# A change to a kernel

A Trainium2 kernel in Tile for eight cores. Each change is traced through the code before it is run; then its result is given, and at the end why.

## The inputs

From the reference program:

~~~python
kernel_name = 'mk_prb_d1_jaxref_r8_7a5701'
~~~

The reference program's inputs, by name, type and shape, before any split over the cores:

~~~text
L0_attn_x: bfloat16 [16, 512, 128]
L0_attn_Wqkv: bfloat16 [128, 384]
L0_attn_bqkv: bfloat16 [384]
L0_attn_Wout: bfloat16 [128, 128]
L0_attn_bout: bfloat16 [128]
L0_ffn_router_w1: bfloat16 [128, 128]
L0_ffn_router_w2: bfloat16 [128, 16]
L0_ffn_w1: bfloat16 [16, 128, 256]
L0_ffn_w2: bfloat16 [16, 128, 256]
L0_ffn_w3: bfloat16 [16, 256, 128]
~~~

## The kernel

This version passes the check below.

~~~python
from contextlib import ExitStack
import ml_dtypes
import numpy as np
import concourse.bass as bass
from concourse import mybir
BF = mybir.dt.bfloat16
F32 = mybir.dt.float32
F16 = mybir.dt.float16
U32 = mybir.dt.uint32
ACT = mybir.ActivationFunctionType
ALU = mybir.AluOpType
AX = mybir.AxisListType
PSUM = bass.MemoryType.PSUM
def input_shard_spec():
    return {"L0_attn_x": (("core_a", "core_b", "hbm"), None, None)}
def _rope_table():
    theta = 10000.0 ** (-np.arange(0, 8, 2, dtype=np.float32) / 8)
    freqs = np.arange(512, dtype=np.float32)[:, None] * theta[None, :]
    emb = np.concatenate([np.sin(freqs), np.cos(freqs)], axis=-1)
    both = np.stack([emb / np.sqrt(8.0), emb], axis=1).astype(np.float32)
    return np.ascontiguousarray(both.reshape(128, 4, 2, 8))
def kernel(tc, ins, outs):
    nc = tc.nc
    x, out = ins["L0_attn_x"], outs[0]
    wqkv, bqkv = ins["L0_attn_Wqkv"], ins["L0_attn_bqkv"]
    wout, bout = ins["L0_attn_Wout"], ins["L0_attn_bout"]
    rw1, rw2 = ins["L0_ffn_router_w1"], ins["L0_ffn_router_w2"]
    w1, w2, w3 = ins["L0_ffn_w1"], ins["L0_ffn_w2"], ins["L0_ffn_w3"]
    d_rope = nc.inline_tensor(_rope_table(), name="rope")
    d_id32 = nc.inline_tensor(np.eye(128, dtype=np.float32), name="id32")
    d_id16 = nc.inline_tensor(np.eye(128).astype(ml_dtypes.bfloat16), name="id16")
    d_iotap = nc.inline_tensor(
        (np.arange(128)[:, None] + 128 * np.arange(4)[None, :]).astype(np.float32), name="iotap")
    d_top = nc.dram_tensor("top_scratch", [2, 64, 32], F32)
    d_iota = nc.inline_tensor(
        np.broadcast_to(np.arange(512), (128, 512)).astype(np.float16).copy(), name="iota")
    d_topi = nc.dram_tensor("topi_scratch", [64, 32], F16)
    d_zero = nc.inline_tensor(np.zeros((128, 512), dtype=ml_dtypes.bfloat16), name="zeros")
    with ExitStack() as es:
        const = es.enter_context(tc.tile_pool(name="const", bufs=1))
        work = es.enter_context(tc.tile_pool(name="work", bufs=2))
        ps_s = es.enter_context(tc.tile_pool(name="ps_s", bufs=2, space=PSUM))
        ps_t = es.enter_context(tc.tile_pool(name="ps_t", bufs=3, space=PSUM))
        ps_v = es.enter_context(tc.tile_pool(name="ps_v", bufs=1, space=PSUM))
        man = es.enter_context(tc.manual_schedule(engines={
            mybir.EngineType.PE, mybir.EngineType.Activation, mybir.EngineType.DVE,
            mybir.EngineType.Pool, mybir.EngineType.SP}))
        x_sb = const.tile([128, 8, 128], BF, name="x_sb")
        xr = x[:, :, :].rearrange("b (p t) d -> p b t d", t=4)
        w_hi = const.tile([128, 384], BF, name="w_hi")
        bias = const.tile([128, 384], BF, name="bias")
        rope = const.tile([128, 4, 2, 8], F32, name="rope_sb")
        id32 = const.tile([128, 128], F32, name="id32_sb")
        id16 = const.tile([128, 128], BF, name="id16_sb")
        nc.vector.memset(bias[:], 0.0)
        nc.sync.dma_start(out=x_sb[:, 0:4, :], in_=xr[:, 0])
        nc.scalar.dma_start(out=w_hi[:], in_=wqkv[:, :])
        nc.scalar.dma_start(out=bias[0:1, :], in_=bqkv[:].unsqueeze(0))
        nc.sync.dma_start(out=id32[:], in_=d_id32[:, :])
        nc.scalar.dma_start(out=rope[:], in_=d_rope[:, :, :, :])
        nc.sync.dma_start(out=id16[:], in_=d_id16[:, :])
        nc.sync.dma_start(out=x_sb[:, 4:8, :], in_=xr[:, 1])
        rw1_b = const.tile([128, 128], BF, name="rw1_b")
        nc.sync.dma_start(out=rw1_b[:], in_=rw1[:, :])
        rw2_b = const.tile([128, 16], BF, name="rw2_b")
        nc.sync.dma_start(out=rw2_b[:], in_=rw2[:, :])
        iotap = const.tile([128, 4], F32, name="iotap_sb")
        nc.sync.dma_start(out=iotap[:], in_=d_iotap[:, :])
        wo_sb = const.tile([128, 128], BF, name="wo_sb")
        nc.sync.dma_start(out=wo_sb[:], in_=wout[:, :])
        bo_sb = const.tile([128, 128], BF, name="bo_sb")
        nc.sync.dma_start(out=bo_sb[:], in_=bout[:].partition_broadcast(128))
        iota = const.tile([128, 512], F16, name="iota_sb")
        nc.sync.dma_start(out=iota[:], in_=d_iota[:, :])
        kz = [const.tile([128, 4, 4, 512], BF, name=f"kz{b}") for b in range(2)]
        def kz_zero(b):
            nc.sync.dma_start(out=kz[b][:].rearrange("p a g k -> p (a g) k"),
                              in_=d_zero[:, :].unsqueeze(1).to_broadcast([128, 16, 512]))
        def kz_fill(b):
            for g in range(4):
                r = slice(32 * g, 32 * g + 32)
                nc.sync.dma_start(out=kz[b][r, :, g, :], in_=kT[b][r, :, :])
        kz_zero(0)
        w1_sb = const.tile([128, 16, 256], BF, name="w1_sb")
        w2_sb = const.tile([128, 16, 256], BF, name="w2_sb")
        w3_sb = const.tile([128, 16, 2, 128], BF, name="w3_sb")
        warm = const.tile([128, 384], BF, name="warm")
        nc.vector.memset(warm[:], 0.0)
        ones = const.tile([128, 128], BF, name="ones")
        nc.vector.memset(ones[:], 1.0)
        dumA = const.tile([128, 1], F32, name="dumA")
        eps = const.tile([128, 1], F32, name="eps")
        nc.vector.memset(eps[:], 1e-5)
        nc.scalar.activation(dumA[:], ones[:, 0:1], ACT.Sqrt)
        qaug = [const.tile([128, 4, 16, 32], BF, name=f"qaug{b}") for b in range(2)]
        kaug = [const.tile([128, 4, 16, 32], BF, name=f"kaug{b}") for b in range(2)]
        vaug = [const.tile([128, 4, 16, 32], BF, name=f"vaug{b}") for b in range(2)]
        def pads(b):
            nc.gpsimd.memset(qaug[b][:, :, :, 24:32], 0.0)
            nc.gpsimd.memset(kaug[b][:, :, :, 24:32], 1.0)
            nc.gpsimd.memset(vaug[b][:, :, :, 8:32], 1.0)
        pads(0)
        def warmup(n):
            pw = ps_v.tile([128, 512], F32, name="p_w", tag="v")
            for _ in range(n):
                nc.tensor.matmul(pw[:, 0:384], lhsT=warm[:, 0:128], rhs=warm[:, 0:384],
                                 start=True, stop=True)
        warmup(14)
        w_rot = const.tile([128, 256], BF, name="w_rot")
        def rotate(src, dst):
            s3 = src[:, 0:256].rearrange("p (h d) -> p h d", d=8)
            d3 = dst[:, 0:256].rearrange("p (h d) -> p h d", d=8)
            nc.gpsimd.tensor_scalar(d3[:, :, 0:4], s3[:, :, 1::2], -1.0, None, ALU.mult)
            nc.gpsimd.tensor_copy(d3[:, :, 4:8], s3[:, :, 0::2])
        rotate(w_hi, w_rot)
        rotate(bias[0:1, :], bias[32:33, :])
        stats = const.tile([128, 8, 6], F32, name="stats")
        mv = const.tile([128, 8, 2], F32, name="mv")
        rstd = const.tile([128, 8], F32, name="rstd")
        ve = const.tile([128, 8], F32, name="ve")
        mhalf = const.tile([128, 4], F32, name="mhalf")
        nc.vector.memset(mhalf[:], -0.5)
        xn = const.tile([128, 8, 128], F32, name="xn")
        xnb = const.tile([128, 8, 128], BF, name="xnb")
        xres = const.tile([128, 8, 128], F32, name="xres")
        def ln_stats(b):
            s = slice(4 * b, 4 * b + 4)
            for t in range(4 * b, 4 * b + 4):
                nc.vector.bn_stats(stats[:, t, :], x_sb[:, t, :])
            for t in range(4 * b, 4 * b + 4):
                nc.vector.bn_aggr(mv[:, t, :], stats[:, t, :])
        def ln_rstd(b):
            s = slice(4 * b, 4 * b + 4)
            if b == 0:
                nc.scalar.activation(ve[:, s], mv[:, s, 1], ACT.Sqrt, bias=eps[:])
                nc.vector.reciprocal(rstd[:, s], ve[:, s])
                nc.scalar.activation(dumA[:], ones[:, 0:1], ACT.Exp)
            else:
                nc.gpsimd.tensor_scalar(ve[:, s], mv[:, s, 1], 1e-5, None, ALU.add)
                nc.gpsimd.tensor_tensor(rstd[:, s], ve[:, s], mhalf[:], ALU.pow)
        def ln_apply(b, eng):
            for t in range(4 * b, 4 * b + 4):
                eng.tensor_scalar(xn[:, t, :], x_sb[:, t, :], mv[:, t, 0:1],
                                  rstd[:, t:t + 1], ALU.subtract, ALU.mult)
        xh = [const.tile([128, 512], BF, name=f"xh{b}") for b in range(2)]
        xl = [const.tile([128, 512], BF, name=f"xl{b}") for b in range(2)]
        qT = [const.tile([128, 4, 512], BF, name=f"qT{b}") for b in range(2)]
        kT = [const.tile([128, 4, 512], BF, name=f"kT{b}") for b in range(2)]
        def tps(name, shape=(128, 512), dt=F32):
            return ps_t.tile(list(shape), dt, name=name, tag="t")
        def sps(name):
            return ps_s.tile([128, 2, 512], F32, name=name, tag="s")
        def xpose_x(b):
            if b == 0:
                pp = [tps("p_xnT", (128, 256)) for _ in range(2)]
                for u in range(2):
                    p = pp[u]
                    for t in range(2):
                        nc.tensor.transpose(p[:, 128 * t:128 * t + 128], xn[:, 2 * u + t, :], id32[:])
                    s = slice(256 * u, 256 * u + 256)
                    nc.scalar.copy(xh[b][:, s], p[:])
                    nc.vector.tensor_tensor(xl[b][:, s], p[:], xh[b][:, s], ALU.subtract)
                warmup(3)
            else:
                p = tps("p_xnT")
                for t in range(4):
                    nc.tensor.transpose(p[:, 128 * t:128 * t + 128], xn[:, 4 + t, :], id32[:])
                xf = work.tile([128, 512], F32, name="xf", tag="f", bufs=5)
                nc.scalar.copy(xh[b][:], p[:])
                nc.scalar.copy(xf[:], p[:])
                nc.gpsimd.tensor_sub(xl[b][:], xf[:], xh[b][:])
        pq_of, tr_of = {}, {}
        def st_a(b, t):
            pq = sps("p_qkv")[:, 0, 0:384] if b == 0 else tps("p_qkv", (128, 384))[:]
            ts = slice(128 * t, 128 * t + 128)
            nc.tensor.matmul(pq, lhsT=ones[:], rhs=bias[:], start=True, stop=False)
            nc.tensor.matmul(pq, lhsT=xh[b][:, ts], rhs=w_hi[:], start=False, stop=False)
            nc.tensor.matmul(pq[:, 0:256], lhsT=xh[b][:, ts], rhs=w_rot[:], start=False, stop=False,
                             skip_group_check=True)
            nc.tensor.matmul(pq[:, 0:256], lhsT=xl[b][:, ts], rhs=w_rot[:], start=False, stop=False,
                             skip_group_check=True)
            nc.tensor.matmul(pq, lhsT=xl[b][:, ts], rhs=w_hi[:], start=False, stop=True)
            pq_of[b, t] = pq
        def st_b(b, t):
            pq = pq_of[b, t]
            tr = work.tile([128, 2, 16, 8], F32, name="trope", tag="trope")
            nc.vector.tensor_tensor(
                tr[:], pq[:, 0:256].rearrange("p (q h d) -> p q h d", q=2, d=8),
                rope[:, t, :, :].unsqueeze(2).to_broadcast([128, 2, 16, 8]), ALU.mult)
            vs = pq[:, 256:384].rearrange("p (h d) -> p h d", d=8)
            if b == 0:
                nc.scalar.copy(vaug[b][:, t, :, 0:8], vs)
            else:
                nc.vector.tensor_copy(vaug[b][:, t, :, 0:8], vs)
            tr_of[b, t] = tr
        def st_c(b, t):
            tr = tr_of[b, t]
            qa, ka = qaug[b][:, t], kaug[b][:, t]
            qd = qa[:, :, 0:16].rearrange("p n (r d) -> p n r d", d=8)
            qs = tr[:, 0].unsqueeze(2).to_broadcast([128, 16, 2, 8])
            kd = ka[:, :, 0:32].rearrange("p n (r d) -> p n r d", d=16)[:, :, :, 0:8]
            ks = tr[:, 1].unsqueeze(2).to_broadcast([128, 16, 2, 8])
            if b == 0:
                nc.vector.tensor_copy(kd, ks)
                nc.scalar.copy(qd, qs)
            else:
                nc.gpsimd.tensor_copy(kd, ks)
                nc.gpsimd.tensor_copy(qd, qs)
            nc.gpsimd.tensor_sub(ka[:, :, 8:16], tr[:, 1], ka[:, :, 0:8])
            nc.gpsimd.tensor_sub(qa[:, :, 16:24], tr[:, 0], qa[:, :, 0:8])
        def st_d(b, t, which):
            aug, dst = ((kaug[b], kT[b]), (qaug[b], qT[b]))[which]
            pt = tps("p_tr", (128, 4, 128), BF)
            for hg in range(4):
                nc.tensor.transpose(
                    pt[:, hg, :],
                    aug[:, t, 4 * hg:4 * hg + 4, :].rearrange("p n s -> p (n s)"), id16[:])
            d = dst[:, :, 128 * t:128 * t + 128]
            if b == 0 and which == 0:
                nc.vector.tensor_copy(d, pt[:])
            else:
                nc.scalar.copy(d, pt[:])
        blocks = [(b, qh, hg) for b in range(2) for qh in range(2) for hg in range(4)]
        pT_of, pv_of, oT_of, qm_of = {}, {}, {}, {}
        def smax(k, i, gp):
            b, qh, hg = blocks[k]
            qs = 256 * qh + 128 * i
            ps = sps("p_s")
            for j in range(2):
                r = slice(64 * gp + 32 * j, 64 * gp + 32 * j + 24)
                nc.tensor.matmul(ps[:, j, :], lhsT=qT[b][r, hg, qs:qs + 128],
                                 rhs=kT[b][r, hg, :], start=True, stop=True)
            h0 = 4 * hg + 2 * gp
            nc.vector.tensor_reduce(qaug[b][:, 2 * qh + i, h0:h0 + 2, 24], ps[:], AX.X, ALU.max,
                                    negate=True)
        def qmax(k):
            b, qh, hg = blocks[k]
            pm = tps("p_m", (128, 256), BF)
            for i in range(2):
                nc.tensor.transpose(
                    pm[:, 128 * i:128 * i + 128],
                    qaug[b][:, 2 * qh + i, 4 * hg:4 * hg + 4, :].rearrange("p n s -> p (n s)"), id16[:])
            qm_of[k] = work.tile([128, 256], BF, name="qm", tag="qm")
            nc.scalar.copy(qm_of[k][:], pm[:])
        attn = [const.tile([128, 4, 128], BF, name=f"attn{b}") for b in range(2)]
        def expo(k, kk, gp):
            b, qh, hg = blocks[k]
            if (kk, gp) == (0, 0):
                pT_of[k] = work.tile([128, 4, 4, 256], BF, name="pT", tag="pT")
            for g in (2 * gp, 2 * gp + 1):
                st = tps("p_st", (128, 2, 256))
                for j in range(2):
                    kt = 2 * kk + j
                    nc.tensor.matmul(st[:, j, :], lhsT=kz[b][:, hg, g, 128 * kt:128 * kt + 128],
                                     rhs=qm_of[k][:], start=True, stop=True)
                nc.scalar.activation(pT_of[k][:, g, 2 * kk:2 * kk + 2, :], st[:], ACT.Exp)
        def pvmm(k, kt):
            b, qh, hg = blocks[k]
            if kt == 0:
                pv_of[k] = ps_v.tile([128, 256], F32, name="p_pv", tag="v")
            for g in range(4):
                nc.tensor.matmul(pv_of[k][32 * g:32 * g + 32, :],
                                 lhsT=vaug[b][:, kt, 4 * hg + g, :],
                                 rhs=pT_of[k][:, g, kt, :], start=kt == 0, stop=kt == 3)
            if kt == 3:
                oT_of[k] = work.tile([128, 256], F32, name="oT", tag="oT")
                nc.scalar.copy(oT_of[k][:], pv_of[k][:])
        def onorm(k):
            b, qh, hg = blocks[k]
            po = tps("p_o", (128, 2, 4, 32))
            for i in range(2):
                nc.tensor.transpose(po[:, i].rearrange("p g s -> p (g s)"),
                                    oT_of[k][:, 128 * i:128 * i + 128], id32[:])
            rl = work.tile([128, 2, 4, 1], F32, name="rl", tag="rl")
            nc.vector.reciprocal(rl[:], po[:, :, :, 8:9])
            nc.vector.tensor_tensor(
                attn[b][:, 2 * qh:2 * qh + 2, 32 * hg:32 * hg + 32].rearrange(
                    "p i (g d) -> p i g d", d=8),
                po[:, :, :, 0:8], rl[:].to_broadcast([128, 2, 4, 8]), ALU.mult)
        NEG = -3.0e38
        logits = const.tile([64, 512], F32, name="logits")
        top = const.tile([64, 2, 32], F32, name="top")
        topi = const.tile([64, 32], F16, name="topi")
        sinfo = const.tile([128, 2, 8], F32, name="sinfo")
        irow = const.tile([128, 2, 512], F16, name="irow")
        sel = const.tile([128, 8, 512], BF, name="sel")
        selT = const.tile([128, 8, 512], BF, name="selT")
        xgT = const.tile([128, 2, 16, 32], BF, name="xgT")
        eo = const.tile([128, 8, 128], BF, name="eo")
        hT = const.tile([128, 16, 2, 2, 32], BF, name="hT")
        rw2_f = const.tile([128, 32], F32, name="rw2_f")
        hid = {}
        def router1(b):
            ph = tps("p_h")
            nc.tensor.matmul(ph[:], lhsT=rw1_b[:], rhs=xh[b][:], start=True, stop=False)
            nc.tensor.matmul(ph[:], lhsT=rw1_b[:], rhs=xl[b][:], start=False, stop=True)
            th = work.tile([128, 512], F32, name="th", tag="f", bufs=5)
            nc.scalar.activation(th[:], ph[:], ACT.Tanh, scale=0.5)
            hf = work.tile([128, 512], F32, name="xf", tag="f", bufs=5)
            nc.scalar.copy(hf[:], ph[:])
            hid[b] = work.tile([128, 512], F32, name="hid", tag="f", bufs=5)
            nc.gpsimd.tensor_mul(th[:], th[:], hf[:])
            nc.gpsimd.tensor_add(hid[b][:], th[:], hf[:])
        def router2():
            pl = tps("p_l", (64, 512))
            for b in range(2):
                nc.tensor.matmul(pl[32 * b:32 * b + 32, :], lhsT=rw2_f[:], rhs=hid[b][:],
                                 start=True, stop=True)
            nc.scalar.copy(logits[:], pl[:])
        idx = const.tile([64, 32], U32, name="idx")
        tv = const.tile([64, 32], F32, name="tv")
        nm = const.tile([64, 1], F32, name="nm")
        z = const.tile([64, 2], F32, name="z")
        ev = const.tile([64, 32], F32, name="ev")
        cur = {0: logits}
        def topk(r, part):
            s = slice(8 * r, 8 * r + 8)
            if part == 0:
                nc.vector.max(tv[:, s], cur[r][:])
                if r == 0:
                    nc.vector.tensor_scalar(nm[:], tv[:, 0:1], -1.0, None, ALU.mult)
                    junk = work.tile([64, 512], BF, name="junk", tag="junk", bufs=1)
                    nc.scalar.activation(junk[:], logits[:], ACT.Exp, bias=nm[:],
                                         accum_out=z[:, 0:1])
            elif part == 1:
                nc.vector.max_index(idx[:, s], tv[:, s], cur[r][:])
            else:
                cur[r + 1] = work.tile([64, 512], F32, name="lg", tag="f", bufs=5)
                nc.vector.match_replace(cur[r + 1][:], tv[:, s], cur[r][:], NEG)
        def topw():
            nc.scalar.activation(ev[:], tv[:], ACT.Exp, bias=nm[:], accum_out=z[:, 1:2])
            nc.gpsimd.tensor_copy(topi[:], idx[:])
            nc.gpsimd.tensor_copy(top[:, 0, :], idx[:])
            nc.sync.dma_start(out=d_topi[:, :], in_=topi[:])
            for b in range(2):
                nc.sync.dma_start(
                    out=irow[:, b, :],
                    in_=d_topi[32 * b:32 * b + 16, :].flatten().partition_broadcast(128))
        def topw2():
            den = work.tile([64, 2], F32, name="den", tag="den")
            nc.vector.scalar_tensor_tensor(den[:, 0:1], z[:, 0:1], 1e-9, z[:, 1:2],
                                           ALU.mult, ALU.add)
            nc.vector.reciprocal(den[:, 1:2], den[:, 0:1])
            nc.vector.tensor_scalar(top[:, 1, :], ev[:], den[:, 1:2], 0.5, ALU.mult, ALU.mult)
            nc.sync.dma_start(out=d_top[:, :, :].rearrange("c p s -> p c s"), in_=top[:])
            for b in range(2):
                for c in range(2):
                    nc.sync.dma_start(
                        out=sinfo[:, c, 4 * b:4 * b + 4],
                        in_=d_top[c, 32 * b:32 * b + 16, :].flatten().rearrange("(j p) -> p j", p=128),
                        allow_slow_non_contiguous=True)
        def mk_selT(b):
            for t in range(4):
                nc.gpsimd.tensor_scalar(selT[:, 4 * b + t, :], irow[:, b, :],
                                        iotap[:, t:t + 1], None, ALU.is_equal)
        def mk_sel(j):
            nc.gpsimd.tensor_scalar(sel[:, j, :], iota[:], sinfo[:, 0, j:j + 1], None,
                                    ALU.is_equal)
        def dispatch(b):
            px = tps("p_xg")
            for t in range(4):
                nc.tensor.matmul(px[:], lhsT=xnb[:, 4 * b + t, :], rhs=selT[:, 4 * b + t, :],
                                 start=t == 0, stop=t == 3)
            nc.scalar.copy(xgT[:, b].rearrange("p e s -> p (e s)"), px[:])
        def ffn_in(e2):
            pg = tps("p_g", (128, 2, 2, 2, 64))
            for e in range(2):
                for c in range(2):
                    for wi, w in enumerate((w1_sb, w2_sb)):
                        nc.tensor.matmul(
                            pg[:, wi, e, c, :].rearrange("p (b s) -> p b s", b=2),
                            lhsT=w[:, 2 * e2 + e, 128 * c:128 * c + 128],
                            rhs=xgT[:, :, 2 * e2 + e, :], start=True, stop=True)
            th = work.tile([128, 256], F32, name="fth", tag="fth")
            nc.scalar.activation(th[:], pg[:, 0].rearrange("p e c n -> p (e c n)"), ACT.Tanh, scale=0.5)
            gv = work.tile([128, 2, 256], F32, name="fgv", tag="fgv")
            nc.scalar.copy(gv[:], pg[:].rearrange("p w e c n -> p w (e c n)"))
            m = work.tile([128, 2, 256], F32, name="fm", tag="fm", bufs=1)
            nc.gpsimd.tensor_mul(m[:, 0], gv[:, 0], gv[:, 1])
            nc.gpsimd.tensor_mul(m[:, 1], m[:, 0], th[:])
            nc.gpsimd.tensor_add(hT[:, 2 * e2:2 * e2 + 2].rearrange("p e c b s -> p (e c b s)"),
                                 m[:, 0], m[:, 1])
        def ffn_out(j0):
            pe = tps("p_eo", (128, 2, 128))
            for jj in range(2):
                b, e4 = (j0 + jj) // 4, (j0 + jj) % 4
                for c in range(2):
                    for el in range(4):
                        e = 4 * e4 + el
                        nc.tensor.matmul(pe[32 * el:32 * el + 32, jj, :], lhsT=hT[:, e, c, b, :],
                                         rhs=w3_sb[:, e, c, :], start=c == 0, stop=c == 1)
            for jj in range(2):
                j = j0 + jj
                nc.scalar.activation(eo[:, j, :], pe[:, jj], ACT.Copy, scale=sinfo[:, 1, j:j + 1])
        units = [(b, qh) for b in range(2) for qh in range(2)]
        y = {u: const.tile([128, 256], BF, name=f"y{u[0]}{u[1]}") for u in units}
        every = {u: const.tile([128, 8, 256], BF, name=f"every{u[0]}{u[1]}") for u in units}
        aT_of, cc_of = {}, {}
        def open_cc():
            cc_of[0] = es.enter_context(tc.collective(
                replica_groups=[list(range(8))], shared_outs=[every[u][:] for u in units], sems=4))
        def final_a(u):
            b, qh = u
            pa = tps("p_at", (128, 256), BF)
            for i in range(2):
                nc.tensor.transpose(pa[:, 128 * i:128 * i + 128], attn[b][:, 2 * qh + i, :], id16[:])
            aT_of[u] = work.tile([128, 256], BF, name="aT", tag="aT", bufs=1)
            nc.scalar.copy(aT_of[u][:], pa[:])
        def final_b(u):
            b, qh = u
            pf = tps("p_f", (128, 2, 128))
            for i in range(2):
                q0 = 256 * qh + 128 * i
                for j in range(4):
                    nc.tensor.matmul(pf[:, i, :], lhsT=sel[:, 4 * b + j, q0:q0 + 128],
                                     rhs=eo[:, 4 * b + j, :], start=j == 0, stop=False)
                nc.tensor.matmul(pf[:, i, :], lhsT=aT_of[u][:, 128 * i:128 * i + 128],
                                 rhs=wo_sb[:], start=False, stop=True)
            t0 = 4 * b + 2 * qh
            nc.vector.tensor_tensor(y[u][:].rearrange("p (i d) -> p i d", i=2), pf[:],
                                    xres[:, t0:t0 + 2, :], ALU.add)
            cc, n = cc_of[0], 2 * b + qh
            inc = cc.remote_dma_broadcast_einops(every[u][:], y[u][:], remote_sem=cc.sems[n],
                                                 repeat="R p f -> S p R f")
            cc.wait_inc(cc.sems[n], inc, acquire=[every[u][:]])
            nc.sync.dma_start(
                out=out[:, :, :].rearrange("(r b) (p t) d -> b p r (t d)", b=2, t=4)[
                    b, :, :, 256 * qh:256 * qh + 256],
                in_=every[u][:])
        pads(1)
        ln_stats(0)
        ln_rstd(0)
        ln_apply(0, nc.vector)
        ln_stats(1)
        ln_rstd(1)
        xpose_x(0)
        for t in range(7):
            if t < 4:
                st_a(0, t)
            if 1 <= t < 5:
                st_b(0, t - 1)
                st_c(0, t - 1)
            if 2 <= t < 6:
                st_d(0, t - 2, 0)
                st_d(0, t - 2, 1)
        kz_fill(0)
        for q in range(2):
            s = slice(8 * q, 8 * q + 8)
            nc.sync.dma_start(out=w1_sb[:, s, :], in_=w1[s, :, :].rearrange("e d f -> d e f"))
            nc.sync.dma_start(out=w2_sb[:, s, :], in_=w2[s, :, :].rearrange("e d f -> d e f"))
            nc.sync.dma_start(out=w3_sb[:, s, :, :],
                              in_=w3[s, :, :].rearrange("e (c f) d -> f e c d", f=128))
        kz_zero(1)
        def rw2_prep():
            nc.gpsimd.memset(rw2_f[:], 0.0)
            nc.gpsimd.tensor_scalar(rw2_f[:, 0:16], rw2_b[:], 0.5, 0.0, ALU.mult, ALU.add)
        def late_pool():
            for t in range(8):
                nc.gpsimd.tensor_copy(xnb[:, t, :], xn[:, t, :])
            for t in range(8):
                nc.gpsimd.tensor_add(xres[:, t, :], x_sb[:, t, :], bo_sb[:])
        LAG = 3
        extra = {}
        def at(step, fn, *args):
            extra.setdefault(step, []).append(lambda: fn(*args))
        at(0, rw2_prep)
        at(0, ln_apply, 1, nc.gpsimd)
        at(1, router1, 0)
        at(5, xpose_x, 1)
        at(8, router1, 1)
        at(12, router2)
        for t in range(4):
            at(10 + 3 * t, st_a, 1, t)
            at(10 + 3 * t, st_b, 1, t)
            at(10 + 3 * t, st_c, 1, t)
            at(13 + 3 * t, st_d, 1, t, 0)
            at(14 + 3 * t, st_d, 1, t, 1)
        at(25, kz_fill, 1)
        at(20, open_cc)
        at(22, late_pool)
        s = 13
        for r in range(4):
            for part in range(3 if r < 3 else 2):
                at(s, topk, r, part)
                s += 1
        at(s, topw)
        at(s + 1, topw2)
        at(s + 2, mk_selT, 0)
        at(s + 2, mk_selT, 1)
        at(37, dispatch, 0)
        at(39, dispatch, 1)
        for e2 in range(8):
            at(41 + int(1.5 * e2), ffn_in, e2)
        for j in range(8):
            at(50 + j, mk_sel, j)
        for j in range(4):
            at(56 + j, ffn_out, 2 * j)
        at(60, final_a, (0, 0))
        at(61, final_b, (0, 0))
        at(62, final_a, (0, 1))
        at(63, final_b, (0, 1))
        BASE = 4 + LAG
        at(4 * 11 + BASE + 8, final_a, (1, 0))
        at(4 * 11 + BASE + 9, final_b, (1, 0))
        for k in range(16):
            at(4 * k + 5, qmax, k)
            for kt in range(4):
                at(4 * k + BASE + 2 + kt, pvmm, k, kt)
            at(4 * k + BASE + 6, onorm, k)
        at(4 * 15 + BASE + 7, final_a, (1, 1))
        at(4 * 15 + BASE + 8, final_b, (1, 1))
        for d in range(64 + BASE + 8):
            if d < 64:
                smax(d // 4, (d % 4) // 2, d % 2)
            e = d - BASE
            if 0 <= e < 64:
                expo(e // 4, (e % 4) // 2, e % 2)
            for fn in extra.get(d, ()):
                fn()
~~~

## The check

Each version is built for the chip and then run in the instruction-level simulator with its race detector on. The run must end, and the outputs must be finite and agree with the reference within bounds. A version can fail by a data race, a semaphore race, a deadlock, NaN or inf, wrong values, a read of memory that it has not written, or a refusal by the build. The simulator fills memory that was never written with NaN and refuses most reads of bytes that still belong to an earlier tile. Tile gives a tile its slot at its first write; tiles of one tag take their slots in the order in which the code first writes them, while other ready work may be reordered; a deadlock over slots is found when the kernel is built. The race detector takes semaphore waits and drains, with what follows from them, as order. Queue order serves between TensorE's matmuls and transposes, except in the row-tile case below; on another engine it does not order a compute instruction's write after an earlier compute instruction's read, whatever the distance. It also counts as data races, when nothing orders them, two engines on one PSUM bank and 32-partition quadrant, reads included; two matmuls from different row tiles of one tiling mode into one bank and quadrant; and two Pool instructions in which different Q7 cores both read or both write the same 16 partitions, the cores being counted from each operand's start partition. A wait on an engine's compute instruction covers its earlier compute instructions. Most reads of SBUF or PSUM bytes last written under another tensor's name are refused, padding included.

## Change 1, to the kernel above

~~~diff
--- before.py
+++ after.py
@@ -263,14 +263,14 @@
                                  lhsT=vaug[b][:, kt, 4 * hg + g, :],
                                  rhs=pT_of[k][:, g, kt, :], start=kt == 0, stop=kt == 3)
             if kt == 3:
-                oT_of[k] = work.tile([128, 256], F32, name="oT", tag="oT")
+                oT_of[k] = work.tile([128, 256], BF, name="oT", tag="oT")
                 nc.scalar.copy(oT_of[k][:], pv_of[k][:])
         def onorm(k):
             b, qh, hg = blocks[k]
-            po = tps("p_o", (128, 2, 4, 32))
+            po = tps("p_o", (128, 2, 4, 32), BF)
             for i in range(2):
                 nc.tensor.transpose(po[:, i].rearrange("p g s -> p (g s)"),
-                                    oT_of[k][:, 128 * i:128 * i + 128], id32[:])
+                                    oT_of[k][:, 128 * i:128 * i + 128], id16[:])
             rl = work.tile([128, 2, 4, 1], F32, name="rl", tag="rl")
             nc.vector.reciprocal(rl[:], po[:, :, :, 8:9])
             nc.vector.tensor_tensor(
@@ -460,60 +460,65 @@
             for t in range(8):
                 nc.gpsimd.tensor_add(xres[:, t, :], x_sb[:, t, :], bo_sb[:])
         LAG = 3
-        extra = {}
+        extra, extra_col = {}, {}
         def at(step, fn, *args):
             extra.setdefault(step, []).append(lambda: fn(*args))
+        def col(step, fn, *args):
+            extra_col.setdefault(step, []).append(lambda: fn(*args))
         at(0, rw2_prep)
         at(0, ln_apply, 1, nc.gpsimd)
         at(1, router1, 0)
-        at(5, xpose_x, 1)
-        at(8, router1, 1)
-        at(12, router2)
+        at(3, xpose_x, 1)
+        at(4, router1, 1)
+        col(6, router2)
         for t in range(4):
-            at(10 + 3 * t, st_a, 1, t)
-            at(10 + 3 * t, st_b, 1, t)
-            at(10 + 3 * t, st_c, 1, t)
-            at(13 + 3 * t, st_d, 1, t, 0)
-            at(14 + 3 * t, st_d, 1, t, 1)
-        at(25, kz_fill, 1)
-        at(20, open_cc)
-        at(22, late_pool)
-        s = 13
+            at(5 + 2 * t, st_a, 1, t)
+            at(5 + 2 * t, st_b, 1, t)
+            at(5 + 2 * t, st_c, 1, t)
+            at(7 + 2 * t, st_d, 1, t, 0)
+            at(7 + 2 * t, st_d, 1, t, 1)
+        at(14, kz_fill, 1)
+        at(10, open_cc)
+        at(11, late_pool)
+        s = 14
         for r in range(4):
             for part in range(3 if r < 3 else 2):
-                at(s, topk, r, part)
+                at(s // 2, topk, r, part)
                 s += 1
-        at(s, topw)
-        at(s + 1, topw2)
-        at(s + 2, mk_selT, 0)
-        at(s + 2, mk_selT, 1)
-        at(37, dispatch, 0)
-        at(39, dispatch, 1)
+        at(s // 2, topw)
+        at((s + 1) // 2, topw2)
+        at((s + 1) // 2, mk_selT, 0)
+        at((s + 1) // 2, mk_selT, 1)
+        at(18, dispatch, 0)
+        at(19, dispatch, 1)
         for e2 in range(8):
-            at(41 + int(1.5 * e2), ffn_in, e2)
+            at(20 + (3 * e2) // 4, ffn_in, e2)
         for j in range(8):
-            at(50 + j, mk_sel, j)
+            at(25 + j // 2, mk_sel, j)
         for j in range(4):
-            at(56 + j, ffn_out, 2 * j)
-        at(60, final_a, (0, 0))
-        at(61, final_b, (0, 0))
-        at(62, final_a, (0, 1))
-        at(63, final_b, (0, 1))
-        BASE = 4 + LAG
-        at(4 * 11 + BASE + 8, final_a, (1, 0))
-        at(4 * 11 + BASE + 9, final_b, (1, 0))
+            col(28 + j // 2, ffn_out, 2 * j)
+        at(30, final_a, (0, 0))
+        at(30, final_b, (0, 0))
+        at(31, final_a, (0, 1))
+        at(31, final_b, (0, 1))
         for k in range(16):
-            at(4 * k + 5, qmax, k)
+            at(2 * k + 2, qmax, k)
             for kt in range(4):
-                at(4 * k + BASE + 2 + kt, pvmm, k, kt)
-            at(4 * k + BASE + 6, onorm, k)
-        at(4 * 15 + BASE + 7, final_a, (1, 1))
-        at(4 * 15 + BASE + 8, final_b, (1, 1))
-        for d in range(64 + BASE + 8):
-            if d < 64:
-                smax(d // 4, (d % 4) // 2, d % 2)
-            e = d - BASE
-            if 0 <= e < 64:
-                expo(e // 4, (e % 4) // 2, e % 2)
+                col(2 * k + LAG + 1 + kt // 2, pvmm, k, kt)
+            at(2 * k + LAG + 3, onorm, k)
+        at(2 * 11 + LAG + 4, final_a, (1, 0))
+        at(2 * 11 + LAG + 5, final_b, (1, 0))
+        at(2 * 15 + LAG + 3, final_a, (1, 1))
+        at(2 * 15 + LAG + 3, final_b, (1, 1))
+        for d in range(32 + LAG + 5):
+            if d < 32:
+                smax(d // 2, d % 2, 0)
+                smax(d // 2, d % 2, 1)
+            e = d - LAG
+            if 0 <= e < 32:
+                expo(e // 2, e % 2, 0)
+                expo(e // 2, e % 2, 1)
             for fn in extra.get(d, ()):
                 fn()
+            for fn in extra_col.get(d, ()):
+                fn()
~~~

### Trace

1. Hunks in order.
 - `onorm`/`pvmm`: `oT` goes from F32 to BF (SBUF, tag "oT", two slots), `po` becomes BF (PSUM tag "t", three slots), and the transposes use `id16`.
 - Scheduler: a second table `extra_col`, run after `extra` in each step; one step now covers two `smax` and two `expo` calls.
 - Batch-1 preparation moves: `xpose_x` 3, `router1` 4, `router2` col 6, `st_*` 5 to 13, `kz_fill` 14, `open_cc` 10, `late_pool` 11.
 - Top-k, dispatch, FFN, `mk_sel` and `ffn_out` move (tags "f", "t"; tiles `sel`, `eo`, `hT`).
 - `final_a`/`final_b` move (tag "aT", `bufs=1`).
 - `qmax`, `pvmm`, `onorm` and the main loop are re-indexed, with d from 0 to 39.

2. Is the BF transpose legal? Input `oT` BF, identity `id16` BF, output `po` BF: the dtypes agree, as the PSUM page of the Trainium skill requires (a transpose writes the input dtype uncast). Each transpose writes 128 contiguous 2-byte elements from byte 0 or 256, so every pair fills an aligned word. VectorE reads column 8 at bf16 alignment, and the skill allows reads of any dtype there. The denominator and numerators are rounded to bf16, about 0.4% at most each, and `attn` was already BF. Nothing fails here.

3. Does the attention pipeline keep producer before consumer?
 - k=0: `smax` at d=0,1; `qmax` at 2; `expo` kk=0 at d=3 and kk=1 at d=4; `pvmm` kt 0,1 in col 4 and kt 2,3 in col 5; `onorm` at 6. Each read follows its write.
 - k=7: `smax` 14,15; `qmax` 16; `expo` 17,18; `pvmm` 18,19; `onorm` 20.
 - k=15: `smax` 30,31; `qmax` 32; `expo` 33,34; `pvmm` 34,35; `onorm` 36.
 
 Tag "qm" has two slots: qm of k is last read at 2k+4, and qm of k+2 is first written at 2k+6. Tag "pT" has two: k is last read at 2k+5, and k+2 is first written at 2k+7. Tag "v" has one: k ends with the copy at 2k+5, and k+1 begins at 2k+6. These rotate without a cycle.

4. Is batch 1 ready for k=8? `st_a`, `st_b`, `st_c` run at 5,7,9,11 and `st_d` at 7,9,11,13. At step 7, `st_d(1,0)` was registered before `st_a(1,1)`. `kz_fill(1)` at 14 follows the last `kT[1]` write at 13; `smax(8)` is at 16 and `expo(8)` at 19. `xpose_x(1)` at 3 follows `ln_apply` at 0, and `router1(1)` at 4 reads `xh[1]`, `xl[1]` from step 3. Closed.

5. Is the router chain in order? `router2` runs in col 6. With s=14, `topk` runs over steps 7,7,8,8,9,9,10,10,11,11,12; `topw` 12, `topw2` 13, `mk_selT` 13. At step 12 `topk(3,1)` is registered before `topw`. Tag "f", five slots: first writes are th, hf, hid, xf, th, hf, hid, then three lg; the first lg follows `router2`'s reads of both hid tiles. `xnb` is written at 11, and `dispatch` reads it at 18 and 19. No gap.

6. FFN: `ffn_in` steps are 20,20,21,22,23,23,24,25; `mk_sel` 25 to 28; `ffn_out` col 28,28,29,29. `final_b(0,0)` at 30 reads `sel` and `eo` after both. `onorm(3)` is at 12 and `onorm(7)` at 20, so `attn[0]` is complete. Data order holds.

7. Which order do the finals take? `at(2 * 11 + LAG + 4, final_a, (1, 0))` gives step 29; `onorm(11)` is at 28, so `attn[1]` is ready. `at(2 * 11 + LAG + 5, final_b, (1, 0))` gives step 30. At step 30 the registration order is `final_a(0,0)`, `final_b(0,0)`, then `qmax(14)`, `onorm(12)`, and last `final_b(1,0)`. Code order is therefore: final_a(1,0), final_a(0,0), final_b(0,0), final_b(1,0).

8. Does one "aT" slot serve that order? `aT_of[u] = work.tile([128, 256], BF, name="aT", tag="aT", bufs=1)`.
 - Step 29: the ACT copy writes aT of (1,0), which takes the slot. Its last reader is the PE matmul `lhsT=aT_of[u]...` in `final_b(1,0)`.
 - Step 30: `final_a(0,0)` has ACT copy aT of (0,0). It needs the slot, so it waits for `final_b(1,0)`'s matmuls.
 - `final_b(0,0)`: on PE, the last matmul of i=0 reads aT of (0,0), so it waits for that copy.
 - `final_b(1,0)`: later on PE, behind that matmul.
 
 The cycle is: copy of (0,0) → slot release → `final_b(1,0)` matmul → PE queue → `final_b(0,0)` matmul → copy of (0,0).

9. Did the earlier version have this overlap? There `final_a(1,0)` was at 44+7+8=59 and `final_b(1,0)` at 60, after `final_a(0,0)` at 60 but before `final_b(0,0)` at 61. The copy of (0,0) waited on ACT for `final_b(1,0)`, whose PE work stood ahead of `final_b(0,0)`; its `pf` still had a slot among three in "t" beside the held `pa`. So no cycle existed. The change moved `final_b(0,0)` from the next step into step 30, ahead of `final_b(1,0)`.

10. Could reordering break the cycle? `tc.manual_schedule(engines={...})` names PE, Activation, DVE, Pool and SP, so their order is the code's. PE cannot take `final_b(1,0)` early. The Python reference `aT_of[u]` is keyed by u, so no reader is redirected to another tile either.

11. Remaining finals: (0,1) at 31 has a then b, and (1,1) at 36 has `onorm(15)`, a, b; the loop reaches 39. Those are sound alone.

12. Weighing: the dtype change and the compressed attention pipeline trace clean. The single "aT" slot is demanded by (0,0) while (1,0) still owes a read placed later on the same PE queue. This depends on no timing, and a deadlock over slots is found when the kernel is built. The forecast is a deadlock.

Verdict before the run: it deadlocks (chance of passing: 4 in 100).

### Result

The version deadlocked.

~~~text
concourse.bass_interp.DeadlockException: Deadlock detected!
Tile aT_1917 (needed by I-1918, InstTensorCopy from kernel.py::408) is waiting for a slot of tag 'aT' (without tag= or offset=, a tile's tag is its name) of pool 'work' (bufs=1); all of that tag's slots are held by aT_1840.
If the tiles on a line above must be live at the same time, raise bufs= for their tag or give some of them another tag.
Core 0, ins I-1924, InstMatmult from kernel.py::417 deadlocked waiting for instruction I-1918, InstTensorCopy from kernel.py::408 to complete in instruction I-1924
Core 0, ins I-1925, InstMatmult from kernel.py::415 deadlocked waiting for instruction I-1924, InstMatmult from kernel.py::417 to start in instruction I-1925
Core 0, ins I-1926, InstMatmult from kernel.py::415 deadlocked waiting for instruction I-1924, InstMatmult from kernel.py::417 to start in instruction I-1926
Core 0, ins I-1926, InstMatmult from kernel.py::415 deadlocked waiting for instruction I-1925, InstMatmult from kernel.py::415 to start in instruction I-1926
Core 0, ins I-1927, InstMatmult from kernel.py::415 deadlocked waiting for instruction I-1926, InstMatmult from kernel.py::415 to start in instruction I-1927
Core 0, ins I-1929, InstMatmult from kernel.py::417 deadlocked waiting for instruction I-1918, InstTensorCopy from kernel.py::408 to complete in instruction I-1929
Core 0, ins I-1929, InstMatmult from kernel.py::417 deadlocked waiting for instruction I-1928, InstMatmult from /opt
~~~

## Trying a fix

Step 8 found this: aT_1840 belongs to (1,0), aT_1917 to (0,0); its copy I-1918 blocks matmul I-1924 of `final_b(0,0)`. One repair is to close (1,0)'s aT use before another begins. `final_b(1,0)` cannot precede `ffn_out` in col 29, so `final_a(1,0)` moves to step 30.

~~~diff
--- before.py
+++ after.py
@@ -507,5 +507,5 @@
                 col(2 * k + LAG + 1 + kt // 2, pvmm, k, kt)
             at(2 * k + LAG + 3, onorm, k)
-        at(2 * 11 + LAG + 4, final_a, (1, 0))
+        at(2 * 11 + LAG + 5, final_a, (1, 0))
         at(2 * 11 + LAG + 5, final_b, (1, 0))
         at(2 * 15 + LAG + 3, final_a, (1, 1))
~~~

At step 30 the order becomes a and b of (0,0), `qmax(14)`, `onorm(12)`, then a and b of (1,0); (0,1) follows at 31. Each aT is read before the next is written, so one slot serves. No memory is added. The "t" tiles of these calls are also consumed locally. What remains is a fault the build stopped short of, such as bf16 rounding or a race; the dependence order traced clean, so a pass is likely. Chance of passing: 85 in 100.

The patched version passed the check.

The run confirms that pairing the (1,0) calls at step 30 lets one slot serve; the patched version was not run on a chip. The patch cures the fault, giving up only the early start of `final_a(1,0)` at step 29. Raising `bufs=1` of tag "aT" is another place, untested. The forecast's "`qmax(14)`, `onorm(12)`" is reversed: k=12 is registered before k=14. Its bf16 and race worries did not show.

## Why change 1 failed

A slot comes back only after all accesses of its tile, and `manual_schedule` lists PE and Activation, so the code's order stands: where a tile's last read shares a queue with work that waits for the next tile of a one-slot tag, the last read has to stand first. The change put b(0,0) ahead of b(1,0) on PE: its matmul I-1924 waits for the copy I-1918, which waits for the slot of aT_1840, whose last reads in b(1,0) stand behind I-1924. Before the change, a(0,0) already waited for b(1,0), but b(1,0) stood ahead of b(0,0) on PE, which kept the wait harmless.

On a chip. The build stops while the instructions are being ordered, so no program exists and nothing reaches a chip.

The trace in hindsight. The forecast of a deadlock was right. Step 8 decided it, on the order in step 7, and step 10 closed the escape. One detail in step 7 is false: "then `qmax(14)`, `onorm(12)`". The loop over k registers `onorm(12)` at k=12 (2*12+3+3 = 30) and `qmax(14)` at k=14 (2*14+2 = 30), so `onorm(12)` comes first. The cycle does not depend on it, since both stand before `final_b(1,0)`. The pass of the patched version bears out, for the simulator, what steps 2 to 6 found about the bf16 transpose and the compressed pipeline.

To carry over. When a change re-times calls that share the slots of a tag under a manual schedule (`bufs=1` is the tightest case), list the first write and last access of each tile in code order, including registration order within a step. Check that nothing which depends on a tile still waiting for a slot, directly or through other queues, precedes on the same queue an access that must free that slot.
